# A change to a kernel

A Trainium2 kernel in raw Bass. Each change is traced through the code before it is run; then its result is given, and at the end why.

## The inputs

From the reference program:

~~~python
kernel_name = 'mk_decoder_preln_d1_seqx_r4_e3e38f'
~~~

The reference program's inputs, by name, type and shape:

~~~text
x: float32 [8, 112, 512]
ctx_2048: float32 [8, 375, 512]
L0_attn_Wq: float32 [512, 512]
L0_attn_Wkv: float32 [512, 256]
L0_attn_Wo: float32 [512, 512]
L0_attn_bo: float32 [512]
L0_xattn_q_w: float32 [512, 512]
L0_xattn_q_b: float32 [512]
L0_xattn_k_w: float32 [512, 512]
L0_xattn_k_b: float32 [512]
L0_xattn_v_w: float32 [512, 512]
L0_xattn_v_b: float32 [512]
L0_xattn_k_img_w: float32 [512, 512]
L0_xattn_k_img_b: float32 [512]
L0_xattn_v_img_w: float32 [512, 512]
L0_xattn_v_img_b: float32 [512]
L0_xattn_o_w: float32 [512, 512]
L0_xattn_o_b: float32 [512]
L0_xattn_norm_q_w: float32 [512]
L0_xattn_norm_k_w: float32 [512]
L0_xattn_norm_k_img_w: float32 [512]
L0_ffn_Wg: float32 [8, 512, 512]
L0_ffn_Wu: float32 [8, 512, 512]
L0_ffn_Wd: float32 [8, 512, 512]
L0_ffn_Wr: float32 [512, 8]
L0_ffn_temperature: float32 [1]
~~~

## The kernel

This version passes the check below. Parts that the changes do not touch are left out, as marked.

~~~python
from contextlib import ExitStack
import numpy as np
import concourse.bass as bass
from concourse import mybir
F32 = mybir.dt.float32
F32R = mybir.dt.float32r
ALU = mybir.AluOpType
ACT = mybir.ActivationFunctionType
AX = mybir.AxisListType
P = 128
B, S, D = 8, 112, 512
C = D // P
NH, HD = 16, 32
G = 4
R = NH // G
IMG, CTX = 257, 375
TXT = CTX - IMG
IMGP = IMG + 1
KEYS = IMGP + TXT
TILE = [P, P, KEYS - 2 * P]
CKEYS = 3 * P
TB = 4
TXTN = TB * TXT
HALF = B // 2 * S
E, F = 8, 512
FC = F // P
NT = B * S // P
NTOK = B * S
# ... lines 29 to 31 left out
WRP = 72
# ... lines 33 to 38 left out
def due(value):
    return not isinstance(value, int) or value > 0
class Count:
    def __init__(self):
        self.base, self.n = 0, 0
    def next(self):
        self.n += 1
        return self.base + self.n
    def enter(self, i, first, per):
        self.start, self.per = self.base + self.n, per
        self.base, self.n = self.start + (i - first) * per, 0
    def leave(self, rounds):
        assert self.n == self.per, (self.n, self.per)
        self.base, self.n = self.start + rounds * self.per, 0
def decoder(nc, x, ctxT, ctx_txt, ctx_last, wkv, wo_attn, bo8, wkT, wkiT, wvT, wviT, wqT, woT, ob, cols,
            wg, wu, wd, wr, out):
    with ExitStack() as ctx:
        base = 16640
        end = 229368
        def at(name, offset, shape, dt=F32):
            size = int(np.prod(shape[1:])) * 4
            assert base + offset + size <= end and offset % 32 == 0, (name, offset, size)
            return nc.alloc_sbuf_tensor_at(name, list(shape), dt, offset=base + offset)
        def pair(name, offset, shape):
            size = int(np.prod(shape[1:])) * 4
            return at(name + "_hi", offset, shape, F32R), at(name + "_lo", offset + size, shape, F32R)
        def sem(name):
            return ctx.enter_context(nc.semaphore(name))
        ident = at("ident", 0, [P, P])
        ones = at("ones", 512, [P, P])
        col = at("col", 1024, [P, NCOLS])
        wr_raw = at("wr_raw", 1184, [P, C, E])
# ... lines 71 to 73 left out
        mv = at("mv", 1728, [S, B, 2])
        lnx, lnr0, lna, rstd = (at(n, 1792 + 32 * i, [S, B]) for i, n in enumerate(("lnx", "lnr0", "lna", "rstd")))
        rm = at("rm", 1920, [S, B])
        meanT = at("meanT", 1952, [P, C, B])
        vT = at("vT", 2080, [P, B])
        vrep = at("vrep", 2112, [P, G, B])
        mcorr = at("mcorr", 2240, [P, B])
        vlast = at("vlast", 2496, [B, D])
        tril = at("tril", 5120, [P, E, E])
        zT = at("zT", 1536, [E, NTOK])
        KT0, VV0, QF0 = 5376, 5376 + 48128, 5376 + 48128 + 49152
        KT = at("KT", KT0, [P, C, B, KEYS])
        VV = at("VV", VV0, [P, B, 3, D])
        wk_hi, wk_lo = pair("wk", VV0, [P, C, D])
        txt_raw = [at(f"txt_raw{t}", VV0 + 16384 + 7552 * t, [P, C, TXTN]) for t in range(2)]
        txt_hi, txt_lo = pair("txt", VV0 + 31488, [P, C, TXTN])
        A0 = QF0
        wki_hi, wki_lo = pair("wki", A0, [P, C, D])
        wv_hi, wv_lo = pair("wv", A0 + 16384, [P, C, D])
        wvi_hi, wvi_lo = pair("wvi", A0 + 32768, [P, C, D])
        woA = at("woA", A0 + 32768, [P, G, D])
        wvA = at("wvA", A0 + 40960, [P, C, P])
        rep = at("rep", A0 + 43008, [P, G, R, HD])
        o8 = at("o8", A0 + 45056, [B, D])
        CT0 = A0 + 49152
        ctx_hi, ctx_lo = zip(*(pair(f"ctx{i}", CT0 + 12288 * i, [P, C, CKEYS]) for i in range(2)))
        w_slot = [at(f"w_slot{i}", CT0 + 8192 * i, [P, C, D]) for i in range(2)]
        ctx_raw = [at(f"ctx_raw{i}", CT0 + 24576 + 6144 * i, [P, C, CKEYS]) for i in range(2)]
        wk_raw = at("wk_raw", CT0 + 24576, [P, C, D])
        KS0 = CT0 + 36864
        ksq, ksum, kx, kr0, ka = (at(n, KS0 + 1504 * i, [P, KEYS]) for i, n in enumerate(("ksq", "ksum", "kx", "kr0", "ka")))
        sel = at("sel", CT0 + 16384, [B, B, S])
        QF = at("QF", QF0, [P, C, NTOK])
        X1 = QF0 + 14336
        xt1_hi, xt1_lo = pair("xt1", X1, [P, C, NTOK])
        wq_hi, wq_lo = pair("wq", X1 + 28672, [P, C, D])
        qsq, qsum, qx, qr0, qa = (at(n, X1 + 45056 + 1792 * i, [P, HALF]) for i, n in enumerate(("qsq", "qsum", "qx", "qr0", "qa")))
# ... lines 111 to 146 stand in the diff
        d_txt = [sem(f"d_txt{t}") for t in range(2)]
        d_w = [sem(f"d_w{i}") for i in range(2)]
        d_ctx = [sem(f"d_ctx{i}") for i in range(2)]
        d_e = [sem(f"d_e{k}") for k in range(3)]
        const_ones = sem("const_ones")
        const_ident = sem("const_ident")
        const_sel = sem("const_sel")
        dve_own = sem("dve_own")
# ... lines 155 to 206 left out
        s_mm = sem("s_mm")
# ... lines 208 to 211 left out
        t_mm = sem("t_mm")
        pt_hi_done = sem("pt_hi_done")
        pt_lo_done = sem("pt_lo_done")
        vs_hi_done = sem("vs_hi_done")
        vs_lo_done = sem("vs_lo_done")
        pv_mm = sem("pv_mm")
        diag_done = sem("diag_done")
        wo_hi_done = sem("wo_hi_done")
        wo_lo_done = sem("wo_lo_done")
        ot_hi_done = sem("ot_hi_done")
        ot_lo_done = sem("ot_lo_done")
        o_mm = sem("o_mm")
        x2_done = sem("x2_done")
        ln2_x = sem("ln2_x")
        ln2_r = sem("ln2_r")
        ln2_done = sem("ln2_done")
        xn2_done = sem("xn2_done")
# ... lines 229 to 234 stand in the diff
        zt_done = sem("zt_done")
        zz_mm = sem("zz_mm")
        z_done = sem("z_done")
        r_act = sem("r_act")
        r_dve = sem("r_dve")
        e_hi_done = sem("e_hi_done")
        e_lo_done = sem("e_lo_done")
# ... lines 242 to 252 left out
        def mm3(pe, o, wh, wl, xh, xl, first, last):
            pe.matmul(o, wh, xh, start=first, stop=False)
            pe.matmul(o, wh, xl, start=False, stop=False)
            return pe.matmul(o, wl, xh, start=False, stop=last)
        def f(t):
            return t.bitcast(F32)
# ... lines 259 to 262 left out
        n_acc = 1 + sum(1 for i in range(1, NTOK) if i % S == 0 or i % P == 0)
        block = ctx.enter_context(nc.Block())
        @block.sync
        def _(sp):
            sp.dma_start(wk_raw[:], wkT).then_inc(d_wk, 16)
            sp.dma_start(txt_raw[0][:], ctx_txt[0]).then_inc(d_txt[0], 16)
            sp.dma_start(X[:], x.rearrange("b q d -> q b d")).then_inc(d_x, 16)
            sp.dma_start(col[:], cols).then_inc(d_small, 16)
            sp.dma_start(wr_raw[:], wr.rearrange("(c p) e -> p c e", p=P)).then_inc(d_wr, 16)
            sp.dma_start(txt_raw[1][:], ctx_txt[1]).then_inc(d_txt[1], 16)
            sp.dma_start(wvA[:], wkv.rearrange("(c p) n -> p c n", p=P)[:, :, P:2 * P]).then_inc(d_attn, 16)
            sp.dma_start(woA[:], wo_attn.rearrange("(g p) n -> p g n", p=P)).then_inc(d_attn, 16)
            sp.dma_start(o8[:], bo8).then_inc(d_attn, 16)
            sp.dma_start(w_slot[0][:], wkiT).then_inc(d_w[0], 16)
            sp.dma_start(w_slot[1][:], wvT).then_inc(d_w[1], 16)
            sp.wait_ge(w_lo_done, 1)
            sp.dma_start(w_slot[0][:], wviT).then_inc(d_w[0], 16)
            sp.wait_ge(wk_lo_done, 1)
            def load_ctx(b, i, par):
                if due(b - 1):
                    sp.wait_ge(ctx_lo_done, b - 1)
                sp.dma_start(ctx_raw[par][:], ctxT[ds(b, 1)].rearrange("a p c n -> (a p) c n")).then_inc(d_ctx[par], 16)
            load_ctx(0, 0, 0)
            load_ctx(1, 0, 1)
            pairs(sp, 1, B // 2, load_ctx)
            if due(B - 1):
                sp.wait_ge(ctx_lo_done, B - 1)
            sp.dma_start(ctx_raw[0][:, :, 0:P], ctx_last).then_inc(d_ctx[0], 16)
            sp.wait_ge(vl_mm, 1)
            sp.dma_start(wq_raw[:], wqT).then_inc(d_wq, 16)
            sp.dma_start(ob_sb[:], ob).then_inc(d_ob, 16)
            sp.wait_ge(vl_done, 1)
            sp.wait_ge(v_evac, 3 * B)
            for b in range(B):
# ... lines 297 to 318 stand in the diff
                    sp.wait_ge(acc_done, NT * (E - 1) + j + 1)
                sp.dma_start(out[j * P:(j + 1) * P, :], acc[:, j, :]).then_inc(d_out, 16)
            sp.wait_ge(d_out, 16 * NT)
        @block.tensor
        def _(pe):
            def ktxt(u):
# ... lines 325 to 327 left out
                if due(u - 3):
                    pe.wait_ge(k_evac, u - 3)
                for k in range(C):
                    mm = mm3(pe, ps[:, c, 0:TXTN], wk_hi[:, k, c * P:(c + 1) * P], wk_lo[:, k, c * P:(c + 1) * P],
                             txt_hi[:, k, :], txt_lo[:, k, :], k == 0, k == C - 1)
                mm.then_inc(ktxt_mm, 1)
# ... lines 334 to 345 left out
            for c in range(C):
                mm = pe.matmul(ps[:, 5, 0:B], wvA[:, c, :], meanT[:, c, :], start=(c == 0), stop=(c == C - 1))
# ... lines 348 to 350 left out
            for g in range(G):
                mm = pe.matmul(ps[:, 6, g * B:(g + 1) * B], rep[:, g, :, :].rearrange("p r d -> p (r d)"), vT[:, :],
# ... lines 353 to 356 left out
            for g in range(G):
                mm = pe.matmul(ps[0:B, 7, :], vrep[:, g, :], woA[:, g, :], start=(g == 0), stop=(g == G - 1))
# ... lines 359 to 371 left out
            def values(b, par, t, last=False):
# ... lines 373 to 375 left out
                for k in range(C):
                    mm = mm3(pe, ps[:, 4 + t, :], ctx_hi[par][:, k, t * P:(t + 1) * P],
                             ctx_lo[par][:, k, t * P:(t + 1) * P], wh[:, k, :], wl[:, k, :], k == 0, k == C - 1)
                mm.then_inc(vl_mm if last else v_mm, 1)
            def project(b, i, par, first=False):
                pe.wait_ge(ctx_lo_done, b + 1)
                for c in range(C):
                    pe.wait_ge(k_evac, 5 + 4 * b + c)
                    for k in range(C):
                        mm = mm3(pe, ps[:, c, 0:IMGP], wki_hi[:, k, c * P:(c + 1) * P], wki_lo[:, k, c * P:(c + 1) * P],
# ... lines 386 to 399 left out
            def transpose_x(b, src, bank, done, free, out_sem):
                pe.wait_ge(done, b + 1)
                if due(b - 1):
                    pe.wait_ge(free, b - 1)
                for c in range(C):
                    mm = pe.transpose(ps[:, bank, c * S:(c + 1) * S], src[b % 2][:, c * P:(c + 1) * P], ident[0:S, 0:S])
                mm.then_inc(out_sem, 1)
# ... lines 407 to 417 left out
            for u in range(2 * C):
# ... lines 419 to 422 left out
                for k in range(C):
                    mm = mm3(pe, ps[:, 2 + c, 0:HALF], wq_hi[:, k, c * P:(c + 1) * P], wq_lo[:, k, c * P:(c + 1) * P],
                             xt1_hi[:, k, h * HALF:(h + 1) * HALF], xt1_lo[:, k, h * HALF:(h + 1) * HALF],
                             k == 0, k == C - 1)
                mm.then_inc(q_mm, 1)
# ... lines 428 to 430 left out
            def scores(n, g, a):
                pe.wait_ge(sk_hi, 2 * n + 2)
                pe.wait_ge(sk_klo, n + 1)
                pe.wait_ge(sk_qlo, n + 1)
                if due(8 * (n - 1) + 4 * a + 4):
                    pe.wait_ge(exp_done, 8 * (n - 1) + 4 * a + 4)
                s = g % 2
                for i, (x_, k_) in enumerate(((qs_hi, ks_hi), (qs_hi, ks_lo), (qs_lo, ks_hi))):
                    for r in (2 * a, 2 * a + 1):
                        rows = slice(HD * r, HD * r + HD)
                        mm = pe.matmul(ps[0:S, r, 0:KEYS], x_[s][rows, :], k_[s][rows, :], start=(i == 0), stop=(i == 2))
                mm.then_inc(s_mm, 1)
            def turn(n, g, t):
                m = 3 * n + t
                pe.wait_ge(norm_done, 4 * n + 4)
                if due(m - 1):
                    pe.wait_ge(pt_lo_done, m - 1)
                k = TILE[t]
                for r in range(R):
                    mm = pe.transpose(ps[0:k, 4 + (g + t) % 2, r * S:(r + 1) * S], prob[g][:, r, t * P:t * P + k],
                                      ident[0:S, 0:S])
                mm.then_inc(t_mm, 1)
            def pv(n, g, t):
                m = 3 * n + t
                pe.wait_ge(vs_lo_done, n + 1)
# ... lines 456 to 503 stand in the diff
                if due(n - 1):
                    pe.wait_ge(hf_done, n - 1)
                for w, bank, done in ((eg, c % 2, gate_mm), (eu, 2 + c % 2, up_mm)):
                    for k in range(C):
                        mm = mm3(pe, ps[:, bank, 0:nt], w[par][0][:, k, c * P:(c + 1) * P], w[par][1][:, k, c * P:(c + 1) * P],
                                 xt_hi[:, k, t0:t0 + nt], xt_lo[:, k, t0:t0 + nt], k == 0, k == C - 1)
                    mm.then_inc(done, 1)
            def down(e, par, part):
                pe.wait_ge(h_lo_done, 8 * e + 4 * part + 4)
                for j in range(4 * part, (4, NT)[part]):
                    d = NT * e + j
                    if due(d - 1):
                        pe.wait_ge(acc_done, d - 1)
                    for k in range(FC):
                        mm = mm3(pe, ps[:, 4 + (par + j) % 2, :], h_hi[:, k, j * P:(j + 1) * P], h_lo[:, k, j * P:(j + 1) * P],
                                 ed[par][0][:, k, :], ed[par][1][:, k, :], k == 0, k == FC - 1)
                    mm.then_inc(down_mm, 1)
            def expert(e, i, par, last=False):
                for c in range(1, FC):
                    gate_up(e, par, 0, c)
                gate_up(e, par, 1, 0)
                pe.wait_ge(e_lo_done, 3 * e + 3)
                down(e, par, 0)
                for c in range(1, FC):
                    gate_up(e, par, 1, c)
                if not last:
                    pe.wait_ge(e_lo_done, 3 * e + 5)
# ... lines 531 to 551 stand in the diff
            down(0, 0, 0)
            for c in range(1, FC):
                gate_up(0, 0, 1, c)
            pe.wait_ge(e_lo_done, 5)
            gate_up(1, 1, 0, 0)
            down(0, 0, 1)
            expert(1, 0, 1)
            pairs(pe, 1, E // 2 - 1, expert)
            expert(E - 2, 0, 0)
            expert(E - 1, 0, 1, True)
        @block.scalar
        def _(act):
            own = Count()
            act.preload_act_table_set("natural_log_exp_and_others")
            def hi(o, i):
                return act.activation(o, i, ACT.Copy)
# ... lines 568 to 572 left out
            hi(wk_hi[:], wk_raw[:]).then_inc(wk_hi_done, 1)
            act.wait_ge(d_txt[0], 16)
            hi(txt_hi[:], txt_raw[0][:]).then_inc(txt_hi_done, 1)
# ... lines 576 to 658 left out
            def stage_kq(b, g):
                n = 4 * b + g
                if due(2 * n - 2):
                    act.wait_ge(s_mm, 2 * n - 2)
                act.activation(ks_hi[g % 2][:, :], KT[:, g, ds(b, 1), :].rearrange("p a n -> p (a n)"),
                               ACT.Copy).then_inc(sk_hi, 1)
                act.activation(qs_hi[g % 2][:, :], QF[:, g, ds(b * S, S)], ACT.Copy).then_inc(sk_hi, 1)
            def stage_v(b, g):
                n = 4 * b + g
                if due(3 * n - 3):
                    act.wait_ge(pv_mm, 3 * n - 3)
                act.activation(vs_hi[g % 2][:, :, :],
                               VV[:, ds(b, 1), :, g * P:(g + 1) * P].rearrange("p a t n -> p (a t) n"),
                               ACT.Copy).then_inc(vs_hi_done, 1)
            def exps(n, g, a):
                act.wait_ge(max_done, 4 * n + 2 * a + 2)
                if due(3 * n - 9):
                    act.wait_ge(t_mm, 3 * n - 9)
                for r in (2 * a, 2 * a + 1):
                    for kind, (k0, k1) in enumerate(((0, IMG), (IMGP, KEYS))):
                        act.activation(prob[g][:, r, k0:k1], ps[0:S, r, k0:k1], ACT.Exp, bias=nmax[:, g, r, kind:kind + 1],
                                       accum_out=psums[:, g, r, kind:kind + 1]).then_inc(exp_done, 1)
# ... lines 681 to 702 stand in the diff
            stage_kq(0, 1)
# ... lines 704 to 733 stand in the diff
                    act.wait_ge(x2t_mm, c + 1)
                    hi(xt_hi[:, :, c * S:(c + 1) * S], ps[:, 4 + c % 2, 0:C * S].rearrange("p (c n) -> p c n", c=C))\
                        .then_inc(xt_hi_done, 1)
                if b + 2 < B:
                    split_o(b + 2)
                if b <= B:
                    c = b - 1
                    act.wait_ge(ln2_x, b)
                    root(lnr0[:, c:b], lnx[:, c:b]).then_inc(ln2_r, 1)
                    act.wait_ge(ln2_done, b)
                    if due(c - 1):
# ... lines 745 to 760 stand in the diff
            act.activation(zone[:], dist[:], ACT.Exp, scale=-1.0 / 0.1).then_inc(r_act, 1)
            act.activation(fb[:], dist[:], ACT.Exp, scale=-1.0 / 0.3).then_inc(r_act, 1)
            def unit(n, nt):
                act.wait_ge(gate_mm, n + 1)
                if due(n - 1):
                    act.wait_ge(hf_done, n - 1)
                return nt
            def gate_up(e, part, c, first=False):
                n = 8 * e + 4 * part + c
                t0, nt = PART[part]
                unit(n, nt)
                act.activation(silu[c % 2][:, 0:nt], ps[:, c % 2, 0:nt], ACT.Silu).then_inc(silu_done, 1)
                act.wait_ge(hf_done, n + 1)
                if due(NT * e - 3 if part == 0 else NT * e):
                    act.wait_ge(down_mm, NT * e - 3 if part == 0 else NT * e)
                hi(h_hi[:, c, t0:t0 + nt], hf[c % 2][:, 0:nt]).then_inc(h_hi_done, 1)
            def expert(e, i, par, last=False):
                for c in range(1, FC):
                    gate_up(e, 0, c)
                    if not last:
                        if due(NT * e):
                            act.wait_ge(down_mm, NT * e)
# ... lines 783 to 787 left out
            act.wait_ge(d_acc, 16 * n_acc)
            act.wait_ge(xt_lo_done, B)
# ... lines 790 to 796 left out
        def _(dve):
            own = Count()
            def lo(o, i, hi_):
                return dve.tensor_tensor(o, i, f(hi_), ALU.subtract)
# ... lines 801 to 903 left out
            for b in range(B + 1):
# ... lines 905 to 909 left out
                if b >= 1:
                    c = b - 1
                    dve.wait_ge(xt1_hi_done, c + 1)
                    lo(xt1_lo[:, :, c * S:(c + 1) * S], ps[:, c % 2, 0:C * S].rearrange("p (c n) -> p c n", c=C), xt1_hi[:, :, c * S:(c + 1) * S]).then_inc(xt1_lo_done, 1)
            for h in range(2):
# ... lines 915 to 917 left out
                dve.tensor_scalar(qx[:], ps[:, 6 + h, 0:HALF], 1.0 / D, RMS_EPS, ALU.mult, ALU.add).then_inc(qx_done, 1)
# ... lines 919 to 924 left out
            def q_lo(b, g):
                n = 4 * b + g
                dve.wait_ge(sk_hi, 2 * n + 2)
                lo(qs_lo[g % 2][:, :], QF[:, g, ds(b * S, S)], qs_hi[g % 2][:, :]).then_inc(sk_qlo, 1)
            def v_lo(b, g):
                n = 4 * b + g
                dve.wait_ge(vs_hi_done, n + 1)
                lo(vs_lo[g % 2][:, :, :], VV[:, ds(b, 1), :, g * P:(g + 1) * P].rearrange("p a t n -> p (a t) n"), vs_hi[g % 2][:, :, :]).then_inc(vs_lo_done, 1)
            def maxima(n, g, a):
                dve.wait_ge(s_mm, 2 * n + a + 1)
                for kind, (k0, k1) in enumerate(((0, IMG), (IMGP, KEYS))):
                    dve.tensor_reduce(nmax[:, g, 2 * a:2 * a + 2, kind], ps[0:S, 2 * a:2 * a + 2, k0:k1], AX.X, ALU.max,
                                      negate=True).then_inc(max_done, 1)
            def reciprocals(n, g, a):
                dve.wait_ge(exp_done, 8 * n + 4 * a + 4)
                dve.reciprocal(prec[:, g, 2 * a:2 * a + 2, :], psums[:, g, 2 * a:2 * a + 2, :]).then_inc(rec_done, 1)
# ... lines 941 to 947 stand in the diff
                for r in range(R):
# ... lines 949 to 976 stand in the diff
            for a in range(2):
# ... lines 978 to 991 stand in the diff
                    dve.wait_ge(o_mm, b)
                    dve.tensor_tensor(X[:, c, :], ps[0:S, c % 4, :], X[:, c, :], ALU.add).then_inc(x2_done, 1)
                    dve.wait_ge(x2_done, b)
                    ln_sums([c])
                    dve.tensor_scalar(lnx[:, c:b], mv[:, c, 1:2], LN_EPS, None, ALU.add).then_inc(ln2_x, 1)
                if b >= 3:
                    t = b - 3
# ... lines 999 to 1017 stand in the diff
            dve.wait_ge(zz_mm, 1)
            dve.tensor_scalar(z[:].rearrange("p t e -> p (t e)"), ps[:, 6, 0:NT * E], itemp, None, ALU.mult).then_inc(r_dve, 1)
            dve.wait_ge(r_act, 1)
            dve.tensor_scalar(inh[:], inh[:], 1.0, None, ALU.add).then_inc(dve_own, 1)
            dve.wait_ge(dve_own, own.next())
            dve.reciprocal(inh[:], inh[:]).then_inc(dve_own, 1)
            dve.wait_ge(dve_own, own.next())
            dve.tensor_scalar(dist[:], inh[:], -ZONE_MID, None, ALU.add).then_inc(dve_own, 1)
            dve.wait_ge(dve_own, own.next())
            dve.tensor_scalar(rnk[:], dist[:], -1.0, None, ALU.mult).then_inc(dve_own, 1)
            dve.wait_ge(dve_own, own.next())
            dve.tensor_tensor(dist[:], dist[:], rnk[:], ALU.max).then_inc(r_dve, 1)
            dve.wait_ge(r_dve, 2)
            dve.tensor_scalar(rnk[:], inh[:], ZONE_LO, None, ALU.is_ge).then_inc(dve_own, 1)
            dve.wait_ge(dve_own, own.next())
            dve.scalar_tensor_tensor(rnk[:], inh[:], ZONE_HI, rnk[:], ALU.is_le, ALU.mult).then_inc(dve_own, 1)
            dve.wait_ge(dve_own, own.next())
            dve.wait_ge(r_act, 3)
            dve.tensor_tensor(wtok[:], zone[:], rnk[:], ALU.mult).then_inc(dve_own, 1)
            dve.wait_ge(dve_own, own.next())
            dve.tensor_reduce(s1[:], wtok[:], AX.X, ALU.add).then_inc(dve_own, 1)
            dve.wait_ge(dve_own, own.next())
            dve.tensor_scalar(s1[:], s1[:], 1e-8, None, ALU.is_lt).then_inc(dve_own, 1)
# ... lines 1041 to 1043 left out
            dve.tensor_tensor(rank2[:], fb_j, fb_e, ALU.is_gt).then_inc(dve_own, 1)
            dve.wait_ge(dve_own, own.next())
            dve.tensor_reduce(rnk[:], rank2[:], AX.X, ALU.add).then_inc(dve_own, 1)
# ... lines 1047 to 1077 left out
            def gate_up(e, part, c):
                n = 8 * e + 4 * part + c
                t0, nt = PART[part]
                dve.wait_ge(silu_done, n + 1)
                dve.wait_ge(up_mm, n + 1)
                if due(n - 1):
                    dve.wait_ge(h_hi_done, n - 1)
                if due(n - 1):
                    dve.wait_ge(h_lo_done, n - 1)
                dve.tensor_tensor(hf[c % 2][:, 0:nt], silu[c % 2][:, 0:nt], ps[:, 2 + c % 2, 0:nt], ALU.mult)\
                   .then_inc(hf_done, 1)
                dve.wait_ge(h_hi_done, n + 1)
                lo(h_lo[:, c, t0:t0 + nt], hf[c % 2][:, 0:nt], h_hi[:, c, t0:t0 + nt]).then_inc(h_lo_done, 1)
# ... lines 1091 to 1116 left out
        def _(pool):
# ... lines 1118 to 1178 left out
            for i in range(4):
                ins = pool.memset(prob[i][:, :, IMG:IMGP], 0.0)
            ins.then_inc(pool_own, 1)
            pool.wait_ge(pool_own, own.next())
            def k_lo(b, g):
                n = 4 * b + g
                pool.wait_ge(sk_hi, 2 * n + 1)
                pool.tensor_tensor(ks_lo[g % 2][:, :], KT[:, g, ds(b, 1), :].rearrange("p a n -> p (a n)"),
                                   f(ks_hi[g % 2][:, :]), ALU.subtract).then_inc(sk_klo, 1)
            def normalise(n, g, a):
                pool.wait_ge(rec_done, 2 * n + a + 1)
                for kind, (k0, k1) in enumerate(((0, IMG), (IMGP, KEYS))):
# ... lines 1191 to 1226 stand in the diff
         "cols", "wg", "wu", "wd", "wr")
def lay_out(i):
    c = np.asarray(i["ctx_2048"])
    t = c.transpose(0, 2, 1).reshape(B, C, P, CTX).transpose(0, 2, 1, 3)
    ctxT = np.zeros((B, P, C, CKEYS), c.dtype)
    ctxT[..., :IMG] = t[..., :IMG]
    ctxT[..., IMGP:KEYS] = t[..., IMG:]
# ... lines 1234 to 1236 left out
    def wT(w):
        return np.asarray(w).T.reshape(C, P, D).transpose(1, 0, 2)
# ... lines 1239 to 1260 left out
~~~

## The check

Each version is built for the chip and then run in the instruction-level simulator with its race detector on. The run must end, and the outputs must be finite and agree with the reference within bounds. A version can fail by a data race, a semaphore race, a deadlock, NaN or inf, wrong values, a read of memory that it has not written, or a refusal by the build. The simulator fills memory that was never written with NaN and refuses most reads of bytes that still belong to an earlier tile. The race detector takes semaphore waits and drains, with what follows from them, as order. Queue order serves between TensorE's matmuls and transposes, except in the row-tile case below; on another engine it does not order a compute instruction's write after an earlier compute instruction's read, whatever the distance. It also counts as data races, when nothing orders them, two engines on one PSUM bank and 32-partition quadrant, reads included; two matmuls from different row tiles of one tiling mode into one bank and quadrant; and two Pool instructions in which different Q7 cores both read or both write the same 16 partitions, the cores being counted from each operand's start partition. A wait on an engine's compute instruction covers its earlier compute instructions. Most reads of SBUF or PSUM bytes last written under another tensor's name are refused, padding included.

## Change 1, to the kernel above

~~~diff
--- before.py
+++ after.py
@@ -111,36 +111,34 @@
         xn1 = [at(f"xn1_{i}", X1 + 54016 + 2048 * i, [S, D]) for i in range(2)]
         wq_raw = at("wq_raw", X1 + 58112, [P, C, D])
         ob_sb = at("ob_sb", X1 + 66304, [S, D])
-        prob = [at(f"prob{i}", X1 + 6016 * i, [S, R, KEYS]) for i in range(4)]
-        a1 = X1 + 24064
-        pt_hi, pt_lo = zip(*(pair(f"pt{i}", a1 + 3584 * i, [P, R * S]) for i in range(2)))
-        ks_hi, ks_lo = zip(*(pair(f"ks{i}", a1 + 7168 + 3008 * i, [P, KEYS]) for i in range(2)))
-        vs_hi, vs_lo = zip(*(pair(f"vs{i}", a1 + 13184 + 3072 * i, [P, 3, P]) for i in range(2)))
-        qs_hi, qs_lo = zip(*(pair(f"qs{i}", a1 + 19328 + 896 * i, [P, S]) for i in range(2)))
-        nmax, psums, prec = (at(n, a1 + 21120 + 128 * i, [S, G, R, 2]) for i, n in enumerate(("nmax", "psums", "prec")))
-        wo_hi, wo_lo = pair("wo", a1 + 21504, [P, C, D])
-        wo_raw = at("wo_raw", a1 + 37888, [P, C, D])
-        ot_hi, ot_lo = zip(*(pair(f"ot{i}", X1 + o, [P, C, S]) for i, o in enumerate((33792, 37376, 40960, 61952))))
-        nmr = at("nmr", a1 + 50176, [S, B])
-        xn2 = [at(f"xn2_{i}", a1 + 46080 + 2048 * i, [S, D]) for i in range(2)]
-        X0 = end - base - 16384
-        X = at("X", X0 // 32 * 32, [S, B, D])
-        w0 = KT0
-        xt_hi, xt_lo = pair("xt", w0 + 49152, [P, C, NTOK])
-        acc = at("acc", w0 + 77824, [P, NT, D])
-        h_hi, h_lo = pair("h", w0 + 92160, [P, FC, NTOK])
-        e_raw = [at(f"e_raw{i}", w0 + 120832 + 8192 * i, [P, C, D]) for i in range(3)]
-        eg, eu, ed = ([pair(f"{n}{i}", w0 + (0, 145408)[i] + 16384 * k, [P, C, D]) for i in range(2)]
-                      for k, n in enumerate(("eg", "eu", "ed")))
-        M0 = w0 + 194560
-        silu = [at(f"silu{i}", M0 + 2048 * i, [P, 4 * P]) for i in range(2)]
-        hf = [at(f"hf{i}", M0 + 4096 + 2048 * i, [P, 4 * P]) for i in range(2)]
-        r0 = M0 + 8192
+        pt_hi, pt_lo = zip(*(pair(f"pt{i}", X1 + 3584 * i, [P, R * S]) for i in range(3)))
+        qs_hi, qs_lo = zip(*(pair(f"qs{i}", X1 + 10752 + 896 * i, [P, S]) for i in range(2)))
+        nmax, psums, prec = (at(n, X1 + 12544 + 128 * i, [S, G, R, 2]) for i, n in enumerate(("nmax", "psums", "prec")))
+        nmr = at("nmr", X1 + 12928, [S, B])
+        wo_raw = at("wo_raw", QF0 + 28672, [P, C, D])
+        prob = [at(f"prob{i}", QF0 + 36864 + 6016 * i, [S, R, KEYS]) for i in range(4)]
+        wo_hi, wo_lo = pair("wo", QF0 + 60928, [P, C, D])
+        ks_hi, ks_lo = zip(*(pair(f"ks{i}", QF0 + 77312 + 3008 * i, [P, KEYS]) for i in range(2)))
+        vs_hi, vs_lo = zip(*(pair(f"vs{i}", QF0 + 83328 + 3072 * i, [P, 3, P]) for i in range(2)))
+        xn2 = [at(f"xn2_{i}", QF0 + 89472 + 2048 * i, [S, D]) for i in range(2)]
+        X0 = (end - base - 16384) // 32 * 32
+        X = at("X", X0, [S, B, D])
+        ot_hi, ot_lo = zip(*(pair(f"ot{i}", VV0 + 16384 + 3584 * i, [P, C, S]) for i in range(4)))
+        r0 = QF0 + 77312
         wr_hi, wr_lo = pair("wr", r0, [P, C, WRP])
-        rank2 = at("rank2", r0, [P, NT, E, E])
-        (z, inh, dist, zone, fb, rnk, wtok) = (at(n, r0 + 2304 + 224 * i, [P, NT, E])
-                                               for i, n in enumerate(("z", "inh", "dist", "zone", "fb", "rnk", "wtok")))
-        s1, s2 = (at(n, r0 + 3872 + 32 * i, [P, NT]) for i, n in enumerate(("s1", "s2")))
+        rank2 = at("rank2", r0 + 2304, [P, NT, E, E])
+        z, inh, dist, zone, fb, rnk = (at(n, r0 + 4096 + 224 * i, [P, NT, E])
+                                       for i, n in enumerate(("z", "inh", "dist", "zone", "fb", "rnk")))
+        s1, s2 = (at(n, r0 + 5440 + 32 * i, [P, NT]) for i, n in enumerate(("s1", "s2")))
+        xt_hi, xt_lo = pair("xt", KT0, [P, C, NTOK])
+        acc = at("acc", KT0 + 28672, [P, NT, D])
+        silu = [at(f"silu{i}", KT0 + 43008 + 2048 * i, [P, 4 * P]) for i in range(2)]
+        wtok = at("wtok", KT0 + 47104, [P, NT, E])
+        h_hi, h_lo = pair("h", QF0, [P, FC, NTOK])
+        e_raw = [at(f"e_raw{i}", QF0 + 28672 + 8192 * i, [P, C, D]) for i in range(3)]
+        eu, ed, eg = ([pair(f"{n}{i}", (VV0, QF0 + 53248)[i] + 16384 * k, [P, C, D]) for i in range(2)]
+                      for k, n in enumerate(("eu", "ed", "eg")))
+        hf = [at(f"hf{i}", QF0 + 102400 + 2048 * i, [P, 4 * P]) for i in range(2)]
         ps = ctx.enter_context(nc.psum_tensor("ps", [P, 8, 512], F32))
         (d_wk, d_x, d_small, d_attn, d_wq, d_ob, d_wo, d_acc, d_wr, d_out, d_vl) = (
             sem(n) for n in ("d_wk", "d_x", "d_small", "d_attn", "d_wq", "d_ob", "d_wo", "d_acc", "d_wr", "d_out", "d_vl"))
@@ -229,6 +227,7 @@
         x2t_mm = sem("x2t_mm")
         xt_hi_done = sem("xt_hi_done")
         xt_lo_done = sem("xt_lo_done")
+        wr_zero = sem("wr_zero")
         wr_hi_done = sem("wr_hi_done")
         wr_lo_done = sem("wr_lo_done")
         z_mm = sem("z_mm")
@@ -297,22 +296,25 @@
                 sp.dma_start(VV[0:1, b, 2, :], vlast[b:b + 1, :]).then_inc(d_vl, 16)
             sp.wait_ge(q_fin, 8)
             sp.dma_start(wo_raw[:], woT).then_inc(d_wo, 16)
-            sp.wait_ge(pv_mm, 3 * B * G)
+            sp.wait_ge(wo_lo_done, 1)
             def load_e(e, i, par):
                 for k, w in enumerate((wg, wu, wd)):
                     if due(3 * e + k - 2):
                         sp.wait_ge(e_lo_done, 3 * e + k - 2)
+                    if isinstance(e, int) and 3 * e + k == 1:
+                        sp.wait_ge(t_mm, 3 * B * G)
                     sp.dma_start(e_raw[k][:], w[ds(e, 1)].rearrange("a (c p) n -> p (a c) n", p=P)).then_inc(d_e[k], 16)
             load_e(0, 0, 0)
-            load_e(1, 0, 1)
-            sp.wait_ge(x2_done, B)
             flat = 0
             while flat < NTOK:
                 b, s = divmod(flat, S)
                 t, p = divmod(flat, P)
                 n = min(S - s, P - p)
+                if s == 0:
+                    sp.wait_ge(x2_done, b + 1)
                 sp.dma_start(acc[p:p + n, t, :], X[s:s + n, b, :]).then_inc(d_acc, 16)
                 flat += n
+            load_e(1, 0, 1)
             pairs(sp, 1, E // 2, load_e)
             for j in range(NT):
                 if due(NT * (E - 1) + j + 1):
@@ -456,48 +458,63 @@
                 pe.wait_ge(pt_lo_done, m + 1)
                 if due(4 * (n - 1)):
                     pe.wait_ge(diag_done, 4 * (n - 1))
-                k, v, p, o = TILE[t], g % 2, (g + t) % 2, ps[:, 6 + g % 2, 0:R * S]
+                k, v, p, o = TILE[t], g % 2, t, ps[:, 6 + g % 2, 0:R * S]
                 mm = mm3(pe, o, vs_hi[v][0:k, t, :], vs_lo[v][0:k, t, :], pt_hi[p][0:k, :], pt_lo[p][0:k, :],
                          t == 0, t == 2)
                 mm.then_inc(pv_mm, 1)
-            def attend(b, ahead=2):
+            def project_out(b):
+                pe.wait_ge(ot_lo_done, b + 1)
+                if due(b - 3):
+                    pe.wait_ge(x2_done, b - 3)
+                for k in range(C):
+                    mm = mm3(pe, ps[0:S, b % 4, :], ot_hi[b % 4][:, k, :], ot_lo[b % 4][:, k, :],
+                             wo_hi[:, k, :], wo_lo[:, k, :], k == 0, k == C - 1)
+                mm.then_inc(o_mm, 1)
+            def attend(b, first=False, last=False):
                 for g in range(G):
-                    n, more = 4 * b + g, g + 2 < G or ahead
-                    n2, g2 = n + 2, (g + 2) % G
-                    turn(n, g, 0)
-                    turn(n, g, 1)
-                    if more:
-                        scores(n2, g2, 0)
-                    pv(n, g, 0)
-                    turn(n, g, 2)
-                    pv(n, g, 1)
-                    if more:
-                        scores(n2, g2, 1)
-                    pv(n, g, 2)
+                    n = 4 * b + g
+                    for t in range(3):
+                        turn(n, g, t)
+                        if t < 2 and not (last and g + 2 >= G):
+                            scores(n + 2, (g + 2) % G, t)
+                        if not (first and 3 * g + t < 2):
+                            back = (t - 2) // 3
+                            pv(n + back, (g + back) % G, (t - 2) % 3)
             pe.wait_ge(q_evac, 8)
             pe.wait_ge(xt1_lo_done, B)
             for n in range(2):
                 for a in range(2):
                     scores(n, n, a)
             pe.wait_ge(qx_done, 2)
-            attend(0)
+            attend(0, first=True)
             with pe.Fori(1, B - 1) as b:
                 attend(b)
-            attend(B - 1, 0)
+            attend(B - 1, last=True)
             pe.wait_ge(wo_lo_done, 1)
             pe.wait_ge(exp_done, 8 * B * G)
-            pe.wait_ge(diag_done, 4 * B * G)
-            for b in range(B + 2):
+            project_out(0)
+            pv(B * G - 1, G - 1, 1)
+            project_out(1)
+            pv(B * G - 1, G - 1, 2)
+            def logits(h):
+                pe.wait_ge(wr_lo_done, 1)
+                pe.wait_ge(xt_lo_done, B // 2 * (h + 1))
+                pe.wait_ge(diag_done, 4 * B * G)
+                for k in range(C):
+                    mm = mm3(pe, ps[0:WRP, 6 + h, 0:HALF], wr_hi[:, k, :], wr_lo[:, k, :],
+                             xt_hi[:, k, h * HALF:(h + 1) * HALF], xt_lo[:, k, h * HALF:(h + 1) * HALF], k == 0, k == C - 1)
+                mm.then_inc(z_mm, 1)
+            for b in range(2, B + 2):
                 if b < B:
-                    pe.wait_ge(ot_lo_done, b + 1)
-                    if due(b - 3):
-                        pe.wait_ge(x2_done, b - 3)
-                    for k in range(C):
-                        mm = mm3(pe, ps[0:S, b % 4, :], ot_hi[b % 4][:, k, :], ot_lo[b % 4][:, k, :],
-                                 wo_hi[:, k, :], wo_lo[:, k, :], k == 0, k == C - 1)
-                    mm.then_inc(o_mm, 1)
-                if b >= 2:
-                    transpose_x(b - 2, xn2, 4 + b % 2, xn2_done, xt_lo_done, x2t_mm)
+                    project_out(b)
+                if b == B:
+                    logits(0)
+                transpose_x(b - 2, xn2, 4 + b % 2, xn2_done, xt_lo_done, x2t_mm)
+            logits(1)
+            pe.wait_ge(zt_done, 2)
+            for j in range(NT):
+                mm = pe.transpose(ps[:, 6, j * E:(j + 1) * E], zT[:, j * P:(j + 1) * P], ident[0:E, 0:E])
+            mm.then_inc(zz_mm, 1)
             def gate_up(e, par, part, c):
                 n = 8 * e + 4 * part + c
                 t0, nt = PART[part]
@@ -531,21 +548,9 @@
                     gate_up(e + 1, 1 - par, 0, 0)
                 down(e, par, 1)
             pe.wait_ge(xt_lo_done, B)
+            pe.wait_ge(x2_done, B)
             pe.wait_ge(e_lo_done, 2)
-            gate_up(0, 0, 0, 0)
-            pe.wait_ge(wr_lo_done, 1)
-            pe.wait_ge(diag_done, 4 * B * G)
-            for h in range(2):
-                for k in range(C):
-                    mm = mm3(pe, ps[0:WRP, 6 + h, 0:HALF], wr_hi[:, k, :], wr_lo[:, k, :],
-                             xt_hi[:, k, h * HALF:(h + 1) * HALF], xt_lo[:, k, h * HALF:(h + 1) * HALF], k == 0, k == C - 1)
-                mm.then_inc(z_mm, 1)
-            gate_up(0, 0, 0, 1)
-            pe.wait_ge(zt_done, 2)
-            for j in range(NT):
-                mm = pe.transpose(ps[:, 6, j * E:(j + 1) * E], zT[:, j * P:(j + 1) * P], ident[0:E, 0:E])
-            mm.then_inc(zz_mm, 1)
-            for c in range(2, FC):
+            for c in range(FC):
                 gate_up(0, 0, 0, c)
             gate_up(0, 0, 1, 0)
             pe.wait_ge(e_lo_done, 3)
@@ -681,22 +686,33 @@
             def pt_hi_part(n, g, t):
                 m, k = 3 * n + t, TILE[t]
                 act.wait_ge(t_mm, m + 1)
-                if due(m - 1):
-                    act.wait_ge(pv_mm, m - 1)
-                hi(pt_hi[(g + t) % 2][0:k, :], ps[0:k, 4 + (g + t) % 2, 0:R * S]).then_inc(pt_hi_done, 1)
-            def attend(b, left=3):
+                if due(m - 2):
+                    act.wait_ge(pv_mm, m - 2)
+                hi(pt_hi[t][0:k, :], ps[0:k, 4 + (g + t) % 2, 0:R * S]).then_inc(pt_hi_done, 1)
+            def split_o(b):
+                if due(b - 3):
+                    act.wait_ge(o_mm, b - 3)
+                hi(ot_hi[b % 4][:, :, :], QF[:, :, b * S:(b + 1) * S]).then_inc(ot_hi_done, 1)
+            def attend(b, last=False):
                 for g in range(G):
                     n = 4 * b + g
                     pt_hi_part(n, g, 0)
+                    if not last or g + 1 < G:
+                        exps(n + 1, (g + 1) % G, 1)
+                    else:
+                        split_o(1)
                     pt_hi_part(n, g, 1)
-                    if g + 3 < G or left:
+                    if not last or g + 3 < G:
                         stage_kq(b + (g + 3) // G, (g + 3) % G)
-                    if g + 1 < G or left:
+                    if last and g == G - 1:
+                        split_o(2)
+                    pt_hi_part(n, g, 2)
+                    if not last or g + 2 < G:
+                        exps(n + 2, (g + 2) % G, 0)
+                    elif g == 2:
+                        split_o(0)
+                    if not last or g + 1 < G:
                         stage_v(b + (g + 1) // G, (g + 1) % G)
-                    pt_hi_part(n, g, 2)
-                    if g + 2 < G or left:
-                        for a in range(2):
-                            exps(n + 2, (g + 2) % G, a)
             act.wait_ge(k_fin, 8 * B)
             act.wait_ge(q_fin, 8)
             stage_kq(0, 0)
@@ -704,30 +720,20 @@
             act.wait_ge(d_vl, 16 * B)
             stage_v(0, 0)
             act.wait_ge(qx_done, 2)
-            for n in range(2):
-                for a in range(2):
-                    exps(n, n, a)
+            for n, a in ((0, 0), (0, 1), (1, 0)):
+                exps(n, n, a)
             stage_kq(0, 2)
             act.wait_ge(d_wo, 16)
             hi(wo_hi[:], wo_raw[:]).then_inc(wo_hi_done, 1)
             attend(0)
             with act.Fori(1, B - 1) as b:
                 attend(b)
-            attend(B - 1, 0)
+            attend(B - 1, last=True)
             def split_e(e, par, k, count):
                 if due(count):
                     act.wait_ge(d_e[k], count)
                 w = (eg, eu, ed)[k]
                 act.activation(w[par][0][:], e_raw[k][:], ACT.Copy).then_inc(e_hi_done, 1)
-            def split_o(b):
-                if due(b - 3):
-                    act.wait_ge(o_mm, b - 3)
-                hi(ot_hi[b % 4][:, :, :], QF[:, :, b * S:(b + 1) * S]).then_inc(ot_hi_done, 1)
-            act.wait_ge(pv_mm, 3 * B * G)
-            act.wait_ge(diag_done, 4 * B * G)
-            act.wait_ge(wo_lo_done, 1)
-            for b in range(3):
-                split_o(b)
             for b in range(1, B + 3):
                 if b >= 3:
                     c = b - 3
@@ -745,16 +751,17 @@
                         act.wait_ge(x2t_mm, c - 1)
                     act.activation(xn2[c % 2][:], X[:, c, :], ACT.Identity, bias=nmr[:, c:b],
                                    scale=rstd[:, c:b]).then_inc(xn2_done, 1)
-                if b in (4, 6, 8):
-                    split_e(0, 0, b // 2 - 2, 16)
-            act.wait_ge(d_wr, 16)
-            act.wait_ge(wr_hi_done, 1)
-            act.wait_ge(xt_lo_done, B)
-            act.wait_ge(d_acc, 16 * n_acc)
-            hi(wr_hi[:, :, 0:E], wr_raw[:, :, :]).then_inc(wr_hi_done, 1)
-            for h in range(2):
-                act.wait_ge(z_mm, h + 1)
-                act.activation(zT[:, h * HALF:(h + 1) * HALF], ps[0:E, 6 + h, 0:HALF], ACT.Copy).then_inc(zt_done, 1)
+                if b in (2, 4, 8):
+                    split_e(0, 0, (2, 4, 8).index(b), 16)
+                if b == 6:
+                    act.wait_ge(wr_zero, 1)
+                    act.wait_ge(d_wr, 16)
+                    hi(wr_hi[:, :, 0:E], wr_raw[:, :, :]).then_inc(wr_hi_done, 1)
+                if b == B:
+                    act.wait_ge(z_mm, 1)
+                    act.activation(zT[:, 0:HALF], ps[0:E, 6, 0:HALF], ACT.Copy).then_inc(zt_done, 1)
+            act.wait_ge(z_mm, 2)
+            act.activation(zT[:, HALF:NTOK], ps[0:E, 7, 0:HALF], ACT.Copy).then_inc(zt_done, 1)
             act.wait_ge(r_dve, 1)
             act.activation(inh[:], z[:], ACT.Exp, scale=-1.0).then_inc(r_act, 1)
             act.wait_ge(r_dve, 2)
@@ -941,7 +948,7 @@
             def pt_lo_part(n, g, t):
                 m, k, s = 3 * n + t, TILE[t], (g + t) % 2
                 dve.wait_ge(pt_hi_done, m + 1)
-                lo(pt_lo[s][0:k, :], ps[0:k, 4 + s, 0:R * S], pt_hi[s][0:k, :]).then_inc(pt_lo_done, 1)
+                lo(pt_lo[t][0:k, :], ps[0:k, 4 + s, 0:R * S], pt_hi[t][0:k, :]).then_inc(pt_lo_done, 1)
             def diagonal(b, g):
                 n = 4 * b + g
                 dve.wait_ge(pv_mm, 3 * n + 3)
@@ -949,28 +956,27 @@
                     rows = slice(HD * r, HD * r + HD)
                     dve.tensor_scalar(QF[rows, g, ds(b * S, S)], ps[rows, 6 + g % 2, r * S:(r + 1) * S], vbsum[rows, g:g + 1],
                                       None, ALU.add).then_inc(diag_done, 1)
-            def attend(b, left=3):
+            def attend(b, first=False, last=False):
                 for g in range(G):
                     n = 4 * b + g
                     pt_lo_part(n, g, 0)
+                    if not last or g + 1 < G:
+                        reciprocals(n + 1, (g + 1) % G, 0)
+                    v_lo(b, g)
+                    if not (first and g < 2):
+                        diagonal(b - (g < 2), (g - 2) % G)
                     pt_lo_part(n, g, 1)
-                    if g + 1 < G or left:
+                    if not last or g + 1 < G:
                         reciprocals(n + 1, (g + 1) % G, 1)
-                    if g + 2 < G or left:
+                    if not last or g + 2 < G:
                         maxima(n + 2, (g + 2) % G, 0)
                     pt_lo_part(n, g, 2)
-                    if g + 1 < G or left:
-                        v_lo(b + (g + 1) // G, (g + 1) % G)
-                    if g + 3 < G or left:
+                    if not last or g + 2 < G:
+                        maxima(n + 2, (g + 2) % G, 1)
+                    if not last or g + 3 < G:
                         q_lo(b + (g + 3) // G, (g + 3) % G)
-                    if g + 2 < G or left:
-                        maxima(n + 2, (g + 2) % G, 1)
-                    diagonal(b, g)
-                    if g + 2 < G or left:
-                        reciprocals(n + 2, (g + 2) % G, 0)
             q_lo(0, 0)
             q_lo(0, 1)
-            v_lo(0, 0)
             dve.wait_ge(q_fin, 8)
             for a in range(2):
                 maxima(0, 0, a)
@@ -978,14 +984,19 @@
                 maxima(1, 1, a)
             reciprocals(0, 0, 0)
             reciprocals(0, 0, 1)
-            reciprocals(1, 1, 0)
             q_lo(0, 2)
             dve.wait_ge(wo_hi_done, 1)
             lo(wo_lo[:], wo_raw[:], wo_hi[:]).then_inc(wo_lo_done, 1)
-            attend(0)
+            attend(0, first=True)
             with dve.Fori(1, B - 1) as b:
                 attend(b)
-            attend(B - 1, 0)
+            attend(B - 1, last=True)
+            diagonal(B - 1, 2)
+            dve.wait_ge(s_mm, 2 * B * G)
+            dve.memset(f(wr_hi[:]), 0.0).then_inc(dve_own, 1)
+            dve.wait_ge(dve_own, own.next())
+            dve.memset(f(wr_lo[:]), 0.0).then_inc(wr_zero, 1)
+            diagonal(B - 1, 3)
             for b in range(1, B + 3):
                 c = b - 1
                 if b <= B:
@@ -999,19 +1010,16 @@
                     dve.wait_ge(xt_hi_done, t + 1)
                     lo(xt_lo[:, :, t * S:(t + 1) * S], ps[:, 4 + t % 2, 0:C * S].rearrange("p (c n) -> p c n", c=C),
                        xt_hi[:, :, t * S:(t + 1) * S]).then_inc(xt_lo_done, 1)
+                if b == B - 1:
+                    dve.wait_ge(wr_hi_done, 1)
+                    dve.wait_ge(wr_zero, 1)
+                    lo(wr_lo[:, :, 0:E], wr_raw[:, :, :], wr_hi[:, :, 0:E]).then_inc(wr_lo_done, 1)
                 if b <= B:
                     dve.wait_ge(ln2_r, b)
                     refine(rstd[:, c:b], lnr0[:, c:b], lna[:, c:b], lnx[:, c:b]).then_inc(dve_own, 1)
                     dve.wait_ge(dve_own, own.next())
                     dve.scalar_tensor_tensor(nmr[:, c:b], mv[:, c, 0:1], -1.0, rstd[:, c:b], ALU.mult, ALU.mult)\
                        .then_inc(ln2_done, 1)
-            dve.wait_ge(d_acc, 16 * n_acc)
-            dve.wait_ge(xn2_done, B)
-            dve.memset(f(wr_hi[:]), 0.0).then_inc(dve_own, 1)
-            dve.wait_ge(dve_own, own.next())
-            dve.memset(f(wr_lo[:]), 0.0).then_inc(wr_hi_done, 1)
-            dve.wait_ge(wr_hi_done, 2)
-            dve.tensor_tensor(wr_lo[:, :, 0:E], wr_raw[:, :, :], f(wr_hi[:, :, 0:E]), ALU.subtract).then_inc(wr_lo_done, 1)
             itemp = s2[:, 0:1]
             dve.reciprocal(itemp, col[:, TEMP:TEMP + 1]).then_inc(dve_own, 1)
             dve.wait_ge(dve_own, own.next())
@@ -1191,36 +1199,40 @@
                     p = prob[g][:, 2 * a:2 * a + 2, k0:k1]
                     pool.tensor_tensor(p, p, prec[:, g, 2 * a:2 * a + 2, kind:kind + 1].to_broadcast([S, 2, k1 - k0]), ALU.mult)\
                         .then_inc(norm_done, 1)
-            def attend(b, left=3):
+            def attend(b, last=False):
                 for g in range(G):
                     n = 4 * b + g
-                    if g + 1 < G or left:
+                    if not last or g + 1 < G:
+                        normalise(n + 1, (g + 1) % G, 0)
                         normalise(n + 1, (g + 1) % G, 1)
-                    if g + 3 < G or left:
+                    if not last or g + 3 < G:
                         k_lo(b + (g + 3) // G, (g + 3) % G)
-                    if g + 2 < G or left:
-                        normalise(n + 2, (g + 2) % G, 0)
             k_lo(0, 0)
             k_lo(0, 1)
             normalise(0, 0, 0)
             normalise(0, 0, 1)
-            normalise(1, 1, 0)
             k_lo(0, 2)
             attend(0)
             with pool.Fori(1, B - 1) as b:
                 attend(b)
-            attend(B - 1, 0)
+            attend(B - 1, last=True)
             def o_lo(b):
                 pool.wait_ge(ot_hi_done, b + 1)
                 pool.tensor_tensor(ot_lo[b % 4][:, :, :], QF[:, :, b * S:(b + 1) * S], f(ot_hi[b % 4][:, :, :]), ALU.subtract)\
                     .then_inc(ot_lo_done, 1)
             def e_lo(e, par):
-                for k, w in enumerate((eg, eu, ed)):
-                    pool.wait_ge(e_hi_done, 3 * e + k + 1)
-                    pool.tensor_tensor(w[par][1][:], e_raw[k][:], f(w[par][0][:]), ALU.subtract).then_inc(e_lo_done, 1)
+                for k in range(3):
+                    e_lo_part(e, par, k)
+            def e_lo_part(e, par, k):
+                w = (eg, eu, ed)[k]
+                pool.wait_ge(e_hi_done, 3 * e + k + 1)
+                pool.tensor_tensor(w[par][1][:], e_raw[k][:], f(w[par][0][:]), ALU.subtract).then_inc(e_lo_done, 1)
             for b in range(B):
                 o_lo(b)
-            e_lo(0, 0)
+                if b == 5:
+                    e_lo_part(0, 0, 0)
+            e_lo_part(0, 0, 1)
+            e_lo_part(0, 0, 2)
             e_lo(1, 1)
             pairs(pool, 1, E // 2, lambda e, i, par: e_lo(e, par))
 NAMES = ("x", "ctxT", "ctx_txt", "ctx_last", "wkv", "wo_attn", "bo8", "wkT", "wkiT", "wvT", "wviT", "wqT", "woT", "ob",
~~~

### Trace

1. Hunks in order.
- Layout: `prob`, `pt` (three slots), `ks`, `vs`, `qs`, `wo`, `ot`, `xn2`, router, `xt`, `acc` and expert buffers move.
- Semaphores: `wr_zero` is added.
- sync: `load_e(0)` waits `wo_lo_done` and `t_mm`; the acc copies wait `x2_done` per b; `load_e(1)` follows them.
- tensor: `pv` lags two turns; `project_out` and `logits` are added; logits(0) runs at b == 8, before `transpose_x(6)`; `x2_done` is waited before the experts.
- scalar: exps are split by half; `split_o(0..2)` move into the last attend; `wr_hi` is written at b == 6, the first half of `zT` at b == 8, the second after the loop.
- vector: `pt_lo[t]`, lagged diagonals, early `wr` memsets, `wr_lo` at b == 7.
- gpsimd: normalise order; the e0 low parts are interleaved.

2. Space. KT0 = 5376, VV0 = 53504, QF0 = 102656. The limit on offset plus size is 229368 - 16640 = 212728. X0 = 196344 // 32 * 32 = 196320, and 196320 + 16384 = 212704 fits. Relative to QF0, X starts at 93664; `xn2` ends at 89472 + 4096 = 93568, clear of X. The chain wo_raw 28672..36864, prob ..60928, wo ..77312, ks ..83328, vs ..89472 has no overlap. `hf` ends at 106496, also inside. The build has room.

3. Do the new addresses hit live data at the start of attention? `wo_raw` lies in `xt1_lo` (28672..43008); its DMA follows `sp.wait_ge(q_fin, 8)`. `ks` and `vs` lie over `wq_raw` and `ob_sb`; the scalar engine waits `k_fin` 64 and `q_fin` 8 before `stage_kq(0, 0)`. The readers of `ob_sb` and the waits before the `prob` memsets are in left-out lines, so nothing is decided there.

4. Three `pt` slots: `pt_hi_part` m waits `pv_mm` m-2. Slot t was last used by m-3, whose pv gives count m-2. For m = 3 that is 1; for m = 95, 94. The PSUM bank `4 + (g + t) % 2` has the parity of m, and `turn` waits `pt_lo_done` m-1, which covers m-2. Both hold.

5. Can the lagged `pv` deadlock? In iteration n, pv index m-2 is issued after turn m. `pt_hi_part(n, g, 2)` wants `pv_mm` 3n, issued after turn 3n+1. `stage_v(n+1)` also wants 3n. The diagonal for n-2 wants 3(n-1), issued after turn 3n-2. `scores(n+2)` half 0 wants `exp_done` 8(n+1)+4, given by `exps(n+1, ., 0)` one iteration earlier; half 1 wants 8(n+1)+8, from the exps after `pt_hi_part(n, g, 0)`, whose maxima ran in iteration n-1. At the end pv(31, 3, 1) and pv(31, 3, 2) are issued explicitly, giving 96. No cycle appears.

6. `ot` occupies VV0+16384..30720, inside VV for b = 2..4 (6144 bytes each). `split_o(0)` runs in attend(7), after a wait for `pv_mm` 91; those pv waited `vs_lo_done` of n = 30, so the reads for b ≤ 4 are done. QF of b = 0 is final, since pv n = 30 waited `diag_done` 116. For `split_o(7)` at b = 5 the scalar engine has met `ln2_x` 4, issued after the last diagonal.

7. Expert zero. eg[0] covers VV0+32768..49152, VV b = 5..7; it is written at b == 2 after `ln2_x` 2, which follows `v_lo(7, 3)`, itself behind `vs_hi_done` 32. ed[0] covers `ot`; it is written at b == 8 after `ln2_x` 8, hence after `o_mm` 8. e_raw[0] covers `wo_raw` and waits `wo_lo_done`; e_raw[1] covers `prob` and waits `t_mm` 96. Each of these closes on its own wait.

8. Router weights: `wr` lies over `ks`; `dve.wait_ge(s_mm, 2 * B * G)` is 64, every score. The scalar write waits `wr_zero`; the vector `lo` waits `wr_hi_done` and `wr_zero`. In `logits`, `diag_done` 128 frees banks 6 and 7, while `project_out` uses 0 to 3 and the transposes 4 and 5.

9. What lies under `zT`, now written earlier? `zT = at("zT", 1536, [E, NTOK])`; its first half is 448 floats, 1792 bytes, so 1536..3328 on partitions 0 to 7. `mv` is at 1728, `lnx` at 1792, and `rstd` at 1792 + 96 = 1888..1920 on partitions 0 to 111. So the half covers all of `rstd` on partitions 0 to 7.

10. Who still reads `rstd` then? Scalar b = 8 runs: wait `ln2_x` 8, `root`, wait `ln2_done` 8, wait `x2t_mm` 6, then `act.activation(xn2[c % 2][:], X[:, c, :], ..., scale=rstd[:, c:b]).then_inc(xn2_done, 1)` with c = 7; then `split_e` behind `d_e[2]`; then `act.wait_ge(z_mm, 1)` and the write of `zT[:, 0:HALF]`. The vector engine's accesses to `mv`, `lnx` and `rstd` are covered by `ln2_done` 8. The scalar read of `rstd[:, 7:8]` needs something that follows `xn2_done` 8.

11. Does `z_mm` 1 follow it? logits(0) waits `wr_lo_done` 1, `xt_lo_done` 4 and `diag_done` 128. The last transpose before it on TensorE is `transpose_x(5)` at b = 7, waiting `xn2_done` 6. `transpose_x(6)` and `transpose_x(7)`, which wait 7 and 8, come after logits(0). `wr_lo` is issued in vector iteration 7, with `wr_hi_done` from scalar b = 6. The load behind `d_e[2]` was issued earlier and depends on `t_mm` 96. No chain from `z_mm` 1 or `d_e[2]` reaches `xn2_done` 7 or 8.

12. Does the queue supply the order? The Trainium skill's PSUM page calls the ScalarE queue strict FIFO, but that is about issue; the check does not count queue order on this engine for a write after an earlier read. So the read of `rstd` columns 6 and 7 by the xn2 activations and the overlapping `zT` write are unordered. The removed block had `act.wait_ge(xt_lo_done, B)` before both `zT` writes, which ordered them through all eight transposes. The second half is sound: `z_mm` 2 comes from logits(1), after `transpose_x(7)`.

13. Remaining places: the acc copies wait `x2_done` b+1 at every s == 0, and their segments match `n_acc`. The zz transposes wait `zt_done` 2 before overwriting bank 6. `load_e(1)` waits `e_lo_done` 1, 2, 3, with the first part given by Pool after `o_lo(5)`, which needs only `split_o(5)` at scalar b = 3. No hang there.

14. Weighing: the missing order between the `rstd` reads and the `zT` write is in straight-line code and stands on every schedule. Values would probably be right in practice. No deadlock or space fault was found to precede it. The forecast is a data race in SBUF on the bytes 1888..1920, partitions 0 to 7.

Verdict before the run: it fails with a data race (chance of passing: 10 in 100).

### Result

The version failed with a data race.

~~~text
RaceCondition: Single-core race (core 0)
WRITE(zT_68) without proper synchronization with prior op READ(rstd_60) which is Activation instruction #611, but this WRITE is only synchronized with Activation instructions through #610.
Prior Instruction I-4943 : ACT Activation wait:S[x2t_mm]>=6 out=[dt.float32@xn2_1_146_set:[[512, 112], [1, 512]]] in=[dt.float32@X_147_set+3584:[[4096, 112], [1, 512]], dt.float32@nmr_129_set+7:[[8, 112], [1, 1]], dt.float32@rstd_60_set+7:[[8, 112], [1, 1]], 0] func=ActivationFunctionType.Identity  update:S[xn2_done]++1
Current Instruction I-4947 : ACT Activation wait:S[z_mm]>=1 out=[dt.float32@zT_68_set:[[896, 8], [1, 448]]] in=[dt.float32@ps_set+3072:[[4096, 8], [1, 448]], 0, 1, 0] func=ActivationFunctionType.Copy  update:S[zt_done]++1
~~~

## Trying a fix

Steps 9 to 11 found this fault: `I-4943`, Activation #611, reads `rstd` column 7, and `I-4947` overwrites it as `zT` behind `z_mm` 1 alone, which reaches only #610. The write has to wait for `xn2_done` 8; waiting there leaves logits(0) early.

~~~diff
--- before.py
+++ after.py
@@ -760,4 +760,5 @@
                 if b == B:
                     act.wait_ge(z_mm, 1)
+                    act.wait_ge(xn2_done, B)
                     act.activation(zT[:, 0:HALF], ps[0:E, 6, 0:HALF], ACT.Copy).then_inc(zt_done, 1)
             act.wait_ge(z_mm, 2)
~~~

The eighth xn2 activation raises `xn2_done` to 8 and stands before the new wait in the scalar program; it needs only `ln2_done` 8 and `x2t_mm` 6, so no cycle arises. Its completion covers all scalar reads of `rstd`, and `ln2_done` 8 covers the vector ones. No count or address changes. The remaining risk is a second fault in the moved expert or router buffers, whose later waits partly stand in left-out lines. Chance of passing: 86 in 100.

The patched version passed the check.

The pass confirms that the added wait orders the reported pair and that no count or hang was hidden behind it; the patched version was not run on a chip. The patch cures the fault at its own line and keeps the early router work. It gives up the chance that the `zT` copy starts before the last `xn2` activation has ended. The second `zT` write needs no such wait, since `z_mm` 2 follows `transpose_x(7)`. The sentence before the patch gives `z_mm` 1 too much: #610 belongs to the `root` at b == 8, and it is the scalar engine's earlier wait for `ln2_done` 8 that covers it. The chain of `z_mm` 1 ends earlier in the scalar program.

## Why change 1 failed

The deciding rule is the check's: on ScalarE, queue order does not order a write after an earlier read, whatever the distance. Before the change `act.wait_ge(xt_lo_done, B)` stood ahead of both `zT` writes and ordered all eight reads first.

On a chip the harm is unclear. The Trainium skill's PSUM page calls the ScalarE queue strict FIFO, and its ScalarE page says back-to-back ACTIVATEs overlap by about 93 ns; neither fact decides a write after a read. Here `split_e` sits between the two. Not run on a chip.

The trace in hindsight. The forecast was right. Steps 9 to 11 decided it, with the reported pair.

Step 3, "`ks` and `vs` lie over `wq_raw` and `ob_sb`": `ob_sb` ends at QF0+82688 and `vs` starts at QF0+83328, so only `ks` does.

Step 4, "for m = 95, 94": m-2 is 93.

Step 6, "a wait for `pv_mm` 91": `pt_hi_part(30, 2, 2)` has m = 92 and waits 90. That covers pv through n = 29, hence `diag_done` 112, not 116; the conclusion holds.

Step 12, "columns 6 and 7": column 6 is ordered, since `ln2_done` 8 follows `ln2_r` 8, issued after that read.

Step 3 leaves the `ob_sb` readers to left-out lines. The patched version, which adds only one wait, settles the step 5 and 13 hang doubts under the simulator.

To carry over. When a write is moved earlier and its wait is exchanged for a narrower one, list every buffer under its address and check that the waits ahead of the write, taken together, reach the last access, including reads of small per-partition scale operands on the same engine.
